# A change to a kernel

A Trainium2 kernel in raw Bass. Each change is traced through the code before it is run; then its result is given, and at the end why.

## The inputs

From the reference program:

~~~python
kernel_name = 'mk_sandwich_d1_jaxref_r8_e17496'
_drawn_inputs = setup_inputs
def setup_inputs(seed: int=0):
    np.random.seed(seed)
    _w = jnp.asarray
    def _L0_attn_setup():
        import math
        import jax, jax.numpy as jnp
        import numpy as np
        N_HEADS = 16
        D_EMBED = 128
        key = jax.random.key(seed)
        ks = jax.random.split(key, 5)
        b, l, d = (2, 256, D_EMBED)
        return {'x': jax.random.normal(ks[0], (b, l, d), dtype=jnp.float32), 'w_in': jax.random.normal(ks[1], (3 * d, d), dtype=jnp.float32) * 0.02, 'b_in': jax.random.normal(ks[2], (3 * d,), dtype=jnp.float32) * 0.02, 'w_out': jax.random.normal(ks[3], (d, d), dtype=jnp.float32) * 0.02, 'b_out': jax.random.normal(ks[4], (d,), dtype=jnp.float32) * 0.02}
    _L0_attn_in = _L0_attn_setup()
    def _L0_ffn_setup():
        import jax, jax.numpy as jnp
        import numpy as np
        E = 8
        K = 2
        D = 128
        H = 342
        B, S = (2, 256)
        def _moe_forward(x, centroid, Wg, bg, W1, b1, W2, b2):
            T = x.shape[0] * x.shape[1]
            xs = x.reshape(T, D)
            d2 = jnp.sum(xs * xs, axis=-1, keepdims=True) + jnp.sum(centroid * centroid, axis=-1)[None, :] - 2.0 * (xs @ centroid.T)
            dist = jnp.sqrt(jnp.maximum(d2, 1e-12))
            w, sel = jax.lax.top_k(dist, K)
            w = jax.nn.softmax(w.astype(jnp.float32), axis=1).astype(x.dtype)
            we = jnp.zeros((T, E), dtype=x.dtype).at[jnp.arange(T)[:, None], sel].add(w)
            out = jnp.zeros_like(xs)
            for e in range(E):
                h = jax.nn.silu(xs @ Wg[e] + bg[e]) * (xs @ W1[e] + b1[e])
                out = out + we[:, e:e + 1] * (h @ W2[e] + b2[e])
            return out.reshape(x.shape)
        key = jax.random.key(seed)
        ks = jax.random.split(key, 9)
        scale = 0.02
        return {'x': jax.random.normal(ks[0], (B, S, D), dtype=jnp.float32), 'centroid': jax.random.normal(ks[1], (E, D), dtype=jnp.float32), 'Wg': jax.random.normal(ks[2], (E, D, H), dtype=jnp.float32) * scale, 'bg': jnp.zeros((E, H), dtype=jnp.float32), 'W1': jax.random.normal(ks[3], (E, D, H), dtype=jnp.float32) * scale, 'b1': jnp.zeros((E, H), dtype=jnp.float32), 'W2': jax.random.normal(ks[4], (E, H, D), dtype=jnp.float32) * scale, 'b2': jnp.zeros((E, D), dtype=jnp.float32)}
    _L0_ffn_in = _L0_ffn_setup()
    _d = {'L0_attn_x': _L0_attn_in['x'], 'L0_attn_w_in': _L0_attn_in['w_in'], 'L0_attn_b_in': _L0_attn_in['b_in'], 'L0_attn_w_out': _L0_attn_in['w_out'], 'L0_attn_b_out': _L0_attn_in['b_out'], 'L0_ffn_centroid': _L0_ffn_in['centroid'], 'L0_ffn_Wg': _L0_ffn_in['Wg'], 'L0_ffn_bg': _L0_ffn_in['bg'], 'L0_ffn_W1': _L0_ffn_in['W1'], 'L0_ffn_b1': _L0_ffn_in['b1'], 'L0_ffn_W2': _L0_ffn_in['W2'], 'L0_ffn_b2': _L0_ffn_in['b2']}
    _x0 = _d['L0_attn_x']
    _d['L0_attn_x'] = jax.random.normal(jax.random.fold_in(jax.random.key(seed), 1), (8, 256, 128), dtype=_x0.dtype)
    del _x0
    return _d
def setup_inputs(seed=0):
    import zlib
    import numpy as np
    out = dict(_drawn_inputs(seed))
    spreads = {'L0_ffn_bg': (0.0, 0.293), 'L0_ffn_b1': (0.0, 0.282), 'L0_ffn_b2': (0.0, 0.1)}
    factors = {}
    for name, (base, spread) in spreads.items():
        noise = np.random.default_rng([zlib.crc32(name.encode()), seed]).standard_normal(out[name].shape)
        drawn = base * np.exp(spread * noise) if base else spread * noise
        out[name] = jnp.asarray(drawn.astype(out[name].dtype))
    for name, factor in factors.items():
        out[name] = (out[name] * factor).astype(out[name].dtype)
    return out
~~~

## The kernel

This version passes the check below. Parts that the changes do not touch are left out, as marked.

~~~python
import concourse.bass as bass
from concourse import mybir
from contextlib import ExitStack
def need(eng, sem, value):
    if isinstance(value, int) and value <= 0:
        return
    eng.wait_ge(sem, value)
def sandwich_layer(nc, x, w_qk, b_qk, w_v, b_v, w_o, b_o, cent, wg, bg, w1, b1, w2, b2, parts, head_rows,
                   ident_in, iota_in, out):
    fp32, fp32r, u32 = mybir.dt.float32, mybir.dt.float32r, mybir.dt.uint32
    ALU, ACT, AX = mybir.AluOpType, mybir.ActivationFunctionType, mybir.AxisListType
    NB, L, D = x.shape
    T = L // 128
    E, _, H = wg.shape
    HC = 3
    HP = H // HC
# ... lines 17 to 23 stand in the diff
    LAST = NB - 1
    ctx = ExitStack()
    with ctx:
        def sb(name, shape, dt=fp32):
            return ctx.enter_context(nc.sbuf_tensor(name, shape, dt))
        def sem(name):
            return ctx.enter_context(nc.semaphore(name))
        ident = sb("ident", [128, 128])
        iota = sb("iota", [128, T, E])
        part_sel = sb("part_sel", [128, 4])
        head_sel = sb("head_sel", [128, 4])
        wqk_sb = sb("wqk_sb", [128, QK, 128])
        bqk_raw = sb("bqk_raw", [128, QK])
# ... lines 37 to 45 left out
        w_raw = [sb(f"w_raw{i}", [128, E, H]) for i in range(2)]
        w_hi = [sb(f"w_hi{i}", [128, E, H], fp32r) for i in range(2)]
        w_lo = [sb(f"w_lo{i}", [128, E, H], fp32r) for i in range(2)]
        bg_sb = sb("bg_sb", [HP, E, HC])
        b1_sb = sb("b1_sb", [HP, E, HC])
        w2_sb = sb("w2_sb", [HP + 1, E, HC, D])
        half_pow = sb("half_pow", [128, T, E])
# ... lines 53 to 55 left out
        xnT = sb("xnT", [128, L])
        y_qk = sb("y_qk", [128, QK, L])
        y_sign = sb("y_sign", [128, QK, L], fp32r)
# ... lines 59 to 65 stand in the diff
        opt = sb("opt", [128, T, D])
        optT = sb("optT", [128, L])
        attn = sb("attn", [128, T, D])
        attn_n = sb("attn_n", [128, T, D])
        x1 = sb("x1", [128, 2, T, D])
# ... lines 71 to 78 left out
        dist_sq = sb("dist_sq", [128, T, E])
        dist = sb("dist", [128, T, E])
# ... lines 81 to 90 left out
        silu = sb("silu", [HP, 2, HC, L])
# ... lines 92 to 94 left out
        acc_n = sb("acc_n", [128, T, D])
        spare = sb("spare", [128, 1])
        out_sb = sb("out_sb", [128, 2, T, D])
        stats = {k: sb(f"stats_{k}", [128, T, 6]) for k in ("in", "attn", "mid", "moe")}
        mean_var = {k: sb(f"mean_var_{k}", [128, T, 2]) for k in ("in", "attn", "mid", "moe")}
        var_eps = {k: sb(f"var_eps_{k}", [128, T]) for k in ("in", "attn", "mid", "moe")}
        rstd = {k: sb(f"rstd_{k}", [128, T]) for k in ("in", "attn", "mid", "moe")}
        psum = ctx.enter_context(nc.psum_tensor("psum", [128, 8, 512], fp32))
# ... lines 103 to 115 stand in the diff
        fills = sem("fills")
        bqk_scaled = sem("bqk_scaled")
        cent_sq_done = sem("cent_sq_done")
        cent_ps_ready = sem("cent_ps_ready")
        cent_norm_done = sem("cent_norm_done")
        w_hi_done = sem("w_hi_done")
        w_lo_done = sem("w_lo_done")
# ... lines 123 to 126 left out
        xnT_ready = sem("xnT_ready")
        qk_ps = sem("qk_ps")
        qk_read = sem("qk_read")
        sign_ready = sem("sign_ready")
        part_ready = sem("part_ready")
        q_head_ready = sem("q_head_ready")
        v_ps = sem("v_ps")
        v_ready = sem("v_ready")
        scores_ready = sem("scores_ready")
        max_ready = sem("max_ready")
        exp_done = sem("exp_done")
# ... lines 138 to 149 left out
        x2T_ready = sem("x2T_ready")
# ... lines 151 to 153 left out
        dot_read = sem("dot_read")
        dist_step = sem("dist_step")
        dist_sq_ready = sem("dist_sq_ready")
        dist_ready = sem("dist_ready")
# ... lines 158 to 161 left out
        we_step = sem("we_step")
        we_ready = sem("we_ready")
        gu_ps = sem("gu_ps")
        silu_done = sem("silu_done")
        h_ready = sem("h_ready")
        y_ps = sem("y_ps")
        y_w_ready = sem("y_w_ready")
# ... lines 169 to 175 stand in the diff
            stage(1, 1)
            with eng.Fori(1, NB // 2 - 1) as r:
                stage(2 * r, 0)
                stage(2 * r + 1, 1)
            for s in range(NB - 2, NB + 2):
                stage(s, s % 2)
        def kind(s):
            if not isinstance(s, int):
                return True, True, True
            return s < NB, 1 <= s <= NB, s >= 2
# ... lines 186 to 207 stand in the diff
                need(sp, x1_ready, b - 1)
                sp.dma_start(x_sb[:, par, :, :],
                             x[bass.ds(b, 1), :, :].rearrange("b (t p) d -> p (b t) d", p=128)).then_inc(x_in[par], 16)
            def store(b, par):
# ... lines 212 to 217 stand in the diff
                store(2 * r - 2, 0)
                load(2 * r + 2, 0)
                store(2 * r - 1, 1)
# ... lines 221 to 228 stand in the diff
                for t in range(T):
                    last = nc.tensor.transpose(bank[:, t * 128:(t + 1) * 128], rows[:, t, :], ident[:, :])
                last.then_inc(done, 1)
            def project_transpose(b):
                need(pe, xn_ready, b + 1)
                transpose_rows(misc[0], xn, xnT_ps)
            def project_qk(b, i):
                pe.wait_ge(qk_read, 8 * b + 2 * (i - 1)) if i >= 2 else None
                for n in range(2):
                    last = nc.tensor.matmul(misc[(i + 1) % 2][:, n * L:(n + 1) * L], wqk_sb[:, 2 * i + n, :],
                                            xnT[:, :], start=True, stop=True)
                last.then_inc(qk_ps, 1)
            def project_v(b):
                pe.wait_ge(qk_read, 8 * b + 8)
                for t in range(T):
# ... lines 244 to 262 stand in the diff
                if e == 0:
                    pe.wait_ge(h_ready, E * b + E)
                if e % 2 == 0 and e >= 4:
                    pe.wait_ge(y_w_ready, (E // 2) * b + e // 2 - 1)
                for t in range(T):
                    for c in range(HC):
                        k = HP + (c == 0)
                        last = nc.tensor.matmul(y_bank(e // 2)[:, ((e % 2) * T + t) * D:((e % 2) * T + t + 1) * D],
                                                h_sb[0:k, e, c, t * 128:(t + 1) * 128], w2_sb[0:k, e, c, :],
                                                start=(c == 0), stop=(c == HC - 1))
# ... lines 273 to 283 stand in the diff
                for c in range(HC):
                    for m in range(2):
                        hi = w_hi[m][:, e, c * HP:(c + 1) * HP]
                        lo = w_lo[m][:, e, c * HP:(c + 1) * HP]
                        dst = bank[0:HP, (m * HC + c) * L:(m * HC + c + 1) * L]
                        nc.tensor.matmul(dst, hi, x2_hi[:, :], start=True, stop=False)
                        nc.tensor.matmul(dst, hi, x2_lo[:, :], start=False, stop=False)
                        last = nc.tensor.matmul(dst, lo, x2_hi[:, :], start=False, stop=True)
                last.then_inc(gu_ps, 1)
# ... lines 293 to 333 stand in the diff
                            pe.wait_ge(qk_read, 8 * (s + 1) + 6)
                        else:
                            pe.wait_ge(dot_read, s)
                        pe.wait_ge(opt_ready, s + 1)
                        transpose_rows(misc[1], opt, optT_ps)
                    if e == 3 and has_proj:
                        project_v(s + 1)
                    if e == 4 and has_scores:
                        pe.wait_ge(optT_ready, s + 1)
                        for t in range(T):
# ... lines 344 to 360 stand in the diff
            def evacuate_xnT(b):
                act.wait_ge(xnT_ps, b + 1)
                need(act, v_ps, b)
                nc.scalar.activation(xnT[:, :], misc[0][:, 0:L], ACT.Copy).then_inc(xnT_ready, 1)
            def evacuate_qk(b, i):
                act.wait_ge(qk_ps, 4 * b + i + 1)
                if i == 0:
                    need(act, part_ready, 2 * b)
                for n in range(2):
# ... lines 370 to 383 stand in the diff
                if e >= 2:
                    act.wait_ge(h_ready, E * b + e - 1)
# ... lines 386 to 430 stand in the diff
            def ln_stats(k, src, b):
                step, n = ln_step[k], 5
# ... lines 433 to 439 left out
                nc.vector.tensor_scalar(var_eps[k][:, :], mean_var[k][:, :, 1], EPS, None, ALU.add).then_inc(step, 1)
            def ln_scale(k, dst, src, b, done):
                dve.wait_ge(ln_rstd[k], b + 1)
                for t in range(T):
                    last = nc.vector.tensor_scalar(dst[:, t, :], src[:, t, :], mean_var[k][:, t, 0:1],
                                                   rstd[k][:, t:t + 1], ALU.subtract, ALU.mult)
                last.then_inc(done, 1)
            def norm_input_stats(b, par):
                dve.wait_ge(x_in[par], 16 * ((b - par) // 2 + 1) if isinstance(b, int) else (b - par) * 8 + 16)
                ln_stats("in", x_sb[:, par, :, :], b)
            def norm_input(b, par):
# ... lines 451 to 464 stand in the diff
            def take_v(b):
                dve.wait_ge(v_ps, b + 1)
# ... lines 467 to 478 stand in the diff
                dve.wait_ge(att_w_done, b + 1)
                dve.wait_ge(v_ready, b + 1)
                need(dve, optT_ps, b)
                nc.vector.tensor_tensor(opt[:, :, :].rearrange("p t (h d) -> p (t h) d", d=HD),
                                        v_sb[:, :, :].rearrange("p t (h d) -> p (t h) d", d=HD),
                                        att_w[:, :].unsqueeze(2).to_broadcast([128, T * NH, HD]),
                                        ALU.mult).then_inc(opt_ready, 1)
            def take_attn(b):
                dve.wait_ge(attn_ps, b + 1)
                nc.vector.tensor_tensor(attn[:, :, :], misc[1][:, 0:T * D].rearrange("p (t d) -> p t d", t=T),
                                        bo_sb[:, :].unsqueeze(1).to_broadcast([128, T, D]), ALU.add).then_inc(attn_ready, 1)
                dve.wait_ge(attn_ready, b + 1)
                ln_stats("attn", attn, b)
# ... lines 492 to 497 stand in the diff
            def norm_mid(b, par):
                need(dve, x2T_ps, b)
                ln_scale("mid", x2, x1[:, par, :, :], b, x2_ready)
                dve.wait_ge(x2_ready, b + 1)
                need(dve, dist_step, 2 * b)
                for t in range(T):
                    last = nc.vector.scalar_tensor_tensor(x2_junk[:, t, :], x2[:, t, :], 1.0, x2[:, t, :],
                                                          ALU.mult, ALU.mult, accum_out=x2_norm[:, t:t + 1])
                last.then_inc(x2_norm_done, 1)
            def split_x2(b):
                dve.wait_ge(x2T_ready, b + 1)
# ... lines 509 to 513 left out
            def square_distance(b):
                dve.wait_ge(dot_ps, b + 1)
                dve.wait_ge(x2_norm_done, b + 1)
                nc.vector.scalar_tensor_tensor(dot_d[:, :, :], misc[1][:, 0:T * E].rearrange("p (t e) -> p t e", t=T),
                                               -2.0, cent_norm[:, :, :], ALU.mult, ALU.add).then_inc(dot_read, 1)
# ... lines 519 to 523 left out
            def route(b, par):
                dve.wait_ge(dist_ready, b + 1)
                nc.vector.memset(spare[:, :], 0.0)
                for t in range(T):
                    nc.vector.max(top[:, t, :], dist[:, t, :]).then_inc(route_step, 1)
                dve.wait_ge(route_step, 6 * b + 2)
                nc.vector.tensor_tensor(delta[:, par, :], top[:, :, 1], top[:, :, 0], ALU.subtract).then_inc(delta_ready, 1)
                for t in range(T):
                    nc.vector.max_index(top_idx[:, t, :], top[:, t, :], dist[:, t, :]).then_inc(route_step, 1)
                dve.wait_ge(route_step, 6 * b + 4)
                nc.vector.tensor_copy(top_idf[:, :, :], top_idx[:, :, 0:2]).then_inc(route_step, 1)
                dve.wait_ge(route_step, 6 * b + 5)
                for k in range(2):
                    last = nc.vector.tensor_tensor(pick[:, par, k, :, :], iota[:, :, :],
                                                   top_idf[:, :, k:k + 1].to_broadcast([128, T, E]), ALU.is_equal)
                last.then_inc(route_step, 1)
            def expert_weights(b, par):
                dve.wait_ge(e_delta_ready, b + 1)
                nc.vector.tensor_scalar(den[:, :], e_delta[:, :], 1.0, None, ALU.add).then_inc(we_step, 1)
                dve.wait_ge(we_step, 4 * b + 1)
                nc.vector.reciprocal(w_top[:, 0, :], den[:, :]).then_inc(we_step, 1)
                dve.wait_ge(we_step, 4 * b + 2)
                nc.vector.tensor_tensor(w_top[:, 1, :], e_delta[:, :], w_top[:, 0, :], ALU.mult).then_inc(we_step, 1)
                dve.wait_ge(we_step, 4 * b + 3)
                dve.wait_ge(route_step, 6 * b + 6)
                for k in range(2):
                    last = nc.vector.tensor_tensor(w_pick[:, k, :, :], pick[:, par, k, :, :],
                                                   w_top[:, k, :].unsqueeze(2).to_broadcast([128, T, E]), ALU.mult)
                last.then_inc(we_step, 1)
# ... lines 553 to 562 stand in the diff
                last.then_inc(h_ready, 1)
            def weight_outputs(b, pair):
# ... lines 565 to 571 stand in the diff
                                        .to_broadcast([128, 2 * T, D]),
                                        ALU.mult).then_inc(y_w_ready, 1)
# ... lines 574 to 648 stand in the diff
            def ln_root(k, b):
                pool.wait_ge(ln_step[k], 5 * b + 5)
                nc.gpsimd.tensor_tensor(rstd[k][:, :], var_eps[k][:, :], rsqrt_pow[:, :], ALU.pow).then_inc(ln_rstd[k], 1)
# ... lines 652 to 667 stand in the diff
                        pool.wait_ge(acc_step, (E - 1) * b + 2 * pair - 1 + a)
                        nc.gpsimd.tensor_tensor(acc[:, :], acc[:, :], ya[a], ALU.add).then_inc(acc_step, 1)
            def stage(s, par):
# ... lines 671 to 692 stand in the diff
            nc.gpsimd.memset(h_sb[:, :, 0, :], 1.0).then_inc(fills, 1)
# ... lines 694 to 699 stand in the diff
def kernel(L0_attn_x, L0_attn_w_in, L0_attn_b_in, L0_attn_w_out, L0_attn_b_out, L0_ffn_centroid, L0_ffn_Wg, L0_ffn_bg,
           L0_ffn_W1, L0_ffn_b1, L0_ffn_W2, L0_ffn_b2):
# ... lines 702 to 716 left out
    iota = np.tile(np.arange(experts, dtype=np.float32), (128, 2, 1))
# ... lines 718 to 737 left out
~~~

## The check

Each version is built for the chip and then run in the instruction-level simulator with its race detector on. The run must end, and the outputs must be finite and agree with the reference within bounds. A version can fail by a data race, a semaphore race, a deadlock, NaN or inf, wrong values, a read of memory that it has not written, or a refusal by the build. The simulator fills memory that was never written with NaN and refuses most reads of bytes that still belong to an earlier tile. The race detector takes semaphore waits and drains, with what follows from them, as order. Queue order serves between TensorE's matmuls and transposes, except in the row-tile case below; on another engine it does not order a compute instruction's write after an earlier compute instruction's read, whatever the distance. It also counts as data races, when nothing orders them, two engines on one PSUM bank and 32-partition quadrant, reads included; two matmuls from different row tiles of one tiling mode into one bank and quadrant; and two Pool instructions in which different Q7 cores both read or both write the same 16 partitions, the cores being counted from each operand's start partition. A wait on an engine's compute instruction covers its earlier compute instructions. Most reads of SBUF or PSUM bytes last written under another tensor's name are refused, padding included.

## Change 1, to the kernel above

~~~diff
--- before.py
+++ after.py
@@ -17,7 +17,7 @@
     NH = 16
     HD = D // NH
     G = 4
-    SG = T * G
+    NU = NH * T // 2
     QK = 2 * G
     SCALE = float(HD) ** -0.5
     EPS = 1e-5
@@ -59,7 +59,7 @@
         qk_part = sb("qk_part", [128, QK, L], fp32r)
         q_head = sb("q_head", [128, G, 4, L], fp32r)
         v_sb = sb("v_sb", [128, T, D])
-        neg_max = sb("neg_max", [128, SG, 4])
+        neg_max = sb("neg_max", [128, NU, 2])
         row_sum = sb("row_sum", [128, T * NH])
         rec_sum = sb("rec_sum", [128, T * NH])
         att_w = sb("att_w", [128, T * NH])
@@ -103,13 +103,16 @@
         misc = [psum[:, 6, :], psum[:, 7, :]]
         def gu_bank(e):
             return psum[:, 3 * (e % 2):3 * (e % 2) + 3, :].rearrange("p a b -> p (a b)")
-        def score_bank(g):
-            return psum[:, 2 * (g % 2):2 * (g % 2) + 2, :].rearrange("p a b -> p (a b)")
+        def score_bank(u):
+            return psum[:, (0, 1, 3, 4)[u % 4], :]
         def y_bank(pair):
-            return psum[:, 4 + pair % 2, :]
+            return psum[:, 2 + 3 * (pair % 2), :]
         consts_in = sem("consts_in")
+        ident_in_sem = sem("ident_in_sem")
+        qk_w_in = sem("qk_w_in")
         proj_w_in = sem("proj_w_in")
-        moe_w_in = sem("moe_w_in")
+        w_raw_in = [sem("w_gate_in"), sem("w_up_in")]
+        moe_b_in = sem("moe_b_in")
         moe_w2_in = sem("moe_w2_in")
         x_in = [sem("x_in0"), sem("x_in1")]
         out_sent = [sem("out_sent0"), sem("out_sent1")]
@@ -169,7 +172,7 @@
         acc_step = sem("acc_step")
         acc_n_ready = sem("acc_n_ready")
         out_ready = sem("out_ready")
-        N_CONST, N_PROJ, N_MOE, N_W2 = 4 * 16, 7 * 16, 4 * 16, 2 * 16
+        N_CONST, N_QK, N_PROJ, N_MOE, N_W2 = 3 * 16, 2 * 16, 5 * 16, 2 * 16, 2 * 16
         block = ctx.enter_context(nc.Block())
         def stages(eng, stage):
             stage(0, 0)
@@ -186,22 +189,22 @@
         @block.sync
         def _(sp):
             sp.dma_start(x_sb[:, 0, :, :], x[0].rearrange("(t p) d -> p t d", p=128)).then_inc(x_in[0], 16)
-            sp.dma_start(ident[:, :], ident_in).then_inc(consts_in, 16)
+            sp.dma_start(ident[:, :], ident_in).then_inc(ident_in_sem, 16)
+            sp.dma_start(wqk_sb[:, :, :], w_qk).then_inc(qk_w_in, 16)
+            sp.dma_start(bqk_raw[:, :], b_qk).then_inc(qk_w_in, 16)
             sp.dma_start(part_sel[:, :], parts).then_inc(consts_in, 16)
             sp.dma_start(head_sel[:, :], head_rows).then_inc(consts_in, 16)
-            sp.dma_start(wqk_sb[:, :, :], w_qk).then_inc(proj_w_in, 16)
-            sp.dma_start(bqk_raw[:, :], b_qk).then_inc(proj_w_in, 16)
+            sp.dma_start(iota[:, :, :], iota_in).then_inc(consts_in, 16)
             sp.dma_start(wv_sb[:, :], w_v).then_inc(proj_w_in, 16)
             sp.dma_start(bv_sb[:, :], b_v).then_inc(proj_w_in, 16)
             sp.dma_start(x_sb[:, 1, :, :], x[1].rearrange("(t p) d -> p t d", p=128)).then_inc(x_in[1], 16)
             sp.dma_start(wo_sb[:, :], w_o).then_inc(proj_w_in, 16)
             sp.dma_start(bo_sb[:, :], b_o).then_inc(proj_w_in, 16)
             sp.dma_start(cent_sb[:, :], cent).then_inc(proj_w_in, 16)
-            sp.dma_start(iota[:, :, :], iota_in).then_inc(consts_in, 16)
-            sp.dma_start(w_raw[0][:, :, :], wg.rearrange("e d h -> d e h")).then_inc(moe_w_in, 16)
-            sp.dma_start(w_raw[1][:, :, :], w1.rearrange("e d h -> d e h")).then_inc(moe_w_in, 16)
-            sp.dma_start(bg_sb[:, :, :], bg).then_inc(moe_w_in, 16)
-            sp.dma_start(b1_sb[:, :, :], b1).then_inc(moe_w_in, 16)
+            sp.dma_start(w_raw[0][:, :, :], wg.rearrange("e d h -> d e h")).then_inc(w_raw_in[0], 16)
+            sp.dma_start(w_raw[1][:, :, :], w1.rearrange("e d h -> d e h")).then_inc(w_raw_in[1], 16)
+            sp.dma_start(bg_sb[:, :, :], bg).then_inc(moe_b_in, 16)
+            sp.dma_start(b1_sb[:, :, :], b1).then_inc(moe_b_in, 16)
             sp.dma_start(w2_sb[0:HP, :, :, :], w2.rearrange("e (c p) d -> p e c d", p=HP)).then_inc(moe_w2_in, 16)
             sp.dma_start(w2_sb[HP:HP + 1, :, 0, :], b2.rearrange("(a e) d -> a e d", a=1)).then_inc(moe_w2_in, 16)
             def load(b, par):
@@ -212,6 +215,7 @@
                 need(sp, out_ready, b + 1)
                 sp.dma_start(out[bass.ds(b, 1), :, :].rearrange("b (t p) d -> p (b t) d", p=128),
                              out_sb[:, par, :, :]).then_inc(out_sent[par], 16)
+                sp.wait_ge(out_sent[par], 8 * (b - par) + 16)
             load(2, 0)
             with sp.Fori(1, NB // 2 - 1) as r:
                 load(2 * r + 1, 1)
@@ -221,8 +225,6 @@
             load(LAST, 1)
             for b in range(NB - 4, NB):
                 store(b, b % 2)
-            sp.wait_ge(out_sent[0], 16 * NB // 2)
-            sp.wait_ge(out_sent[1], 16 * NB // 2)
         @block.tensor
         def _(pe):
             def transpose_rows(bank, rows, done):
@@ -244,19 +246,19 @@
                     last = nc.tensor.matmul(misc[0][:, t * D:(t + 1) * D], xnT[:, t * 128:(t + 1) * 128],
                                             wv_sb[:, :], start=True, stop=True)
                 last.then_inc(v_ps, 1)
-            def scores(s, gi):
-                t, g = gi // G, gi % G
-                if gi == 0:
+            def scores(s, u):
+                t, g, half = u // (2 * G), u // 2 % G, u % 2
+                if u == 0:
                     pe.wait_ge(part_ready, 2 * s + 2)
-                if t == 0:
+                if t == 0 and half == 0:
                     pe.wait_ge(q_head_ready, G * s + g + 1)
-                if gi < 2:
-                    need(pe, h_ready, E * (s - 2) + E - 1 + gi)
+                if u < 4:
+                    need(pe, h_ready, E * (s - 2) + E - 1 + u // 2)
                 else:
-                    pe.wait_ge(exp_done, SG * s + gi - 1)
-                for j in range(4):
-                    last = nc.tensor.matmul(score_bank(gi)[:, j * L:(j + 1) * L],
-                                            q_head[:, g, j, t * 128:(t + 1) * 128], qk_part[:, G + g, :],
+                    pe.wait_ge(exp_done, NU * s + u - 3)
+                for n in range(2):
+                    last = nc.tensor.matmul(score_bank(u)[:, n * L:(n + 1) * L],
+                                            q_head[:, g, 2 * half + n, t * 128:(t + 1) * 128], qk_part[:, G + g, :],
                                             start=True, stop=True)
                 last.then_inc(scores_ready, 1)
             def second_product(b, e):
@@ -273,11 +275,12 @@
                 if e % 2:
                     last.then_inc(y_ps, 1)
             def gate_up(b, e):
+                if e < 2:
+                    pe.wait_ge(exp_done, NU * (LAST + 1) if isinstance(b, int) and b == LAST
+                               else NU * (b + 2) - 2 + 2 * e)
+                    need(pe, y_w_ready, (E // 2) * b - 1 + e)
                 if e == 0:
                     pe.wait_ge(x2_lo_ready, b + 1)
-                    pe.wait_ge(exp_done, SG * NB if isinstance(b, int) and b == LAST else SG * (b + 2))
-                elif e == 1:
-                    need(pe, y_w_ready, (E // 2) * b)
                 if e >= 2:
                     pe.wait_ge(h_ready, E * b + e - 1)
                 bank = gu_bank(e)
@@ -293,41 +296,43 @@
             def stage(s, par):
                 has_scores, has_gu, has_y = kind(s)
                 has_proj = not isinstance(s, int) or s < LAST
-                for gi in range(SG):
+                for e in range(-2, E):
                     if has_scores:
-                        scores(s, gi)
-                    if has_y:
-                        second_product(s - 2, gi)
-                    if has_gu and gi == 1:
+                        for u in (2 * e + 4, 2 * e + 5):
+                            if u < NU:
+                                scores(s, u)
+                    if has_y and e >= 0:
+                        second_product(s - 2, e)
+                    if has_gu and e == 1:
                         pe.wait_ge(x2_ready, s)
                         if has_scores:
                             pe.wait_ge(v_ready, s + 1)
                         transpose_rows(misc[0], x2, x2T_ps)
-                    if has_gu and gi == 3:
+                    if has_gu and e == 4:
                         pe.wait_ge(x2T_ready, s)
                         for t in range(T):
                             last = nc.tensor.matmul(misc[1][:, t * E:(t + 1) * E], x2T[:, t * 128:(t + 1) * 128],
                                                     cent_sb[:, :], start=True, stop=True)
                         last.then_inc(dot_ps, 1)
+                    if has_proj and e == 5:
+                        need(pe, x2T_ready, s)
+                        if isinstance(s, int) and s == 0:
+                            pe.wait_ge(v_ready, 1)
+                        project_transpose(s + 1)
+                if has_proj:
+                    need(pe, dot_read, s)
+                    pe.wait_ge(xnT_ready, s + 2)
+                    project_qk(s + 1, 0)
+                    project_qk(s + 1, 1)
                 if isinstance(s, int) and s == 1:
-                    pe.wait_ge(w_lo_done, 2)
+                    pe.wait_ge(w_lo_done, 2 * E)
                     pe.wait_ge(moe_w2_in, N_W2)
-                if has_proj:
-                    need(pe, x2T_ready, s)
-                    if isinstance(s, int) and s == 0:
-                        pe.wait_ge(v_ready, 1)
-                    project_transpose(s + 1)
                 for e in range(E):
                     if has_gu:
                         gate_up(s - 1, e)
                     if e == 0 and has_proj:
-                        pe.wait_ge(xnT_ready, s + 2)
-                        need(pe, dot_read, s)
-                        project_qk(s + 1, 0)
-                        project_qk(s + 1, 1)
+                        project_qk(s + 1, 2)
                     if e == 1 and has_proj:
-                        project_qk(s + 1, 2)
-                    if e == 2 and has_proj:
                         project_qk(s + 1, 3)
                     if e == 2 and has_scores:
                         if has_proj:
@@ -344,17 +349,17 @@
                             last = nc.tensor.matmul(misc[1][:, t * D:(t + 1) * D], optT[:, t * 128:(t + 1) * 128],
                                                     wo_sb[:, :], start=True, stop=True)
                         last.then_inc(attn_ps, 1)
-            pe.wait_ge(consts_in, N_CONST)
+            pe.wait_ge(ident_in_sem, 16)
+            project_transpose(0)
+            pe.wait_ge(xnT_ready, 1)
+            pe.wait_ge(qk_w_in, N_QK)
+            for i in range(QK // 2):
+                project_qk(0, i)
             pe.wait_ge(proj_w_in, N_PROJ)
-            project_transpose(0)
+            project_v(0)
             pe.wait_ge(cent_sq_done, 1)
             pe.wait_ge(fills, 4)
             nc.tensor.matmul(misc[1][:, 0:E], ones[:, :], cent_sq[:, :], start=True, stop=True).then_inc(cent_ps_ready, 1)
-            pe.wait_ge(xnT_ready, 1)
-            pe.wait_ge(cent_norm_done, 2)
-            for i in range(QK // 2):
-                project_qk(0, i)
-            project_v(0)
             stages(pe, stage)
         @block.scalar
         def _(act):
@@ -370,14 +375,14 @@
                     g = 2 * i + n
                     nc.scalar.activation(y_qk[:, g, :], misc[(i + 1) % 2][:, n * L:(n + 1) * L], ACT.Identity,
                                          bias=bqk_sb[:, g:g + 1], scale=SCALE if g < G else 1.0).then_inc(qk_read, 1)
-            def exps(s, gi):
-                act.wait_ge(max_ready, SG * s + gi + 1)
-                if gi == 0:
+            def exps(s, u):
+                act.wait_ge(max_ready, NU * s + u + 1)
+                if u == 0:
                     need(act, att_w_done, s)
-                for j in range(4):
-                    tile = score_bank(gi)[:, j * L:(j + 1) * L]
-                    last = nc.scalar.activation(tile, tile, ACT.Exp, bias=neg_max[:, gi, j:j + 1],
-                                                accum_out=row_sum[:, gi * 4 + j:gi * 4 + j + 1])
+                for n in range(2):
+                    tile = score_bank(u)[:, n * L:(n + 1) * L]
+                    last = nc.scalar.activation(tile, tile, ACT.Exp, bias=neg_max[:, u, n:n + 1],
+                                                accum_out=row_sum[:, 2 * u + n:2 * u + n + 1])
                 last.then_inc(exp_done, 1)
             def gate_silu(b, e):
                 act.wait_ge(gu_ps, E * b + e + 1)
@@ -386,45 +391,47 @@
                 else:
                     need(act, h_ready, E * b + e - 1)
                 for c in range(HC):
-                    last = nc.scalar.activation(silu[:, e % 2, c, :], gu_bank(e)[0:HP, c * L:(c + 1) * L], ACT.Silu,
-                                                bias=bg_sb[:, e, c:c + 1])
-                last.then_inc(silu_done, 1)
+                    nc.scalar.activation(silu[:, e % 2, c, :], gu_bank(e)[0:HP, c * L:(c + 1) * L], ACT.Silu,
+                                                bias=bg_sb[:, e, c:c + 1]).then_inc(silu_done, 1)
             def stage(s, par):
                 has_scores, has_gu, has_y = kind(s)
                 has_proj = not isinstance(s, int) or s < LAST
                 if has_y:
                     act.wait_ge(delta_ready, s - 1)
-                    need(act, we_step, 4 * (s - 2))
                     nc.scalar.activation(e_delta[:, :], delta[:, par, :], ACT.Exp).then_inc(e_delta_ready, 1)
-                for gi in range(SG):
+                for u in range(NU):
                     if has_scores:
-                        exps(s, gi)
-                    if has_gu and gi == 2:
+                        exps(s, u)
+                    if has_gu and u == 7:
                         act.wait_ge(x2T_ps, s)
                         need(act, dot_ps, s - 1)
                         need(act, x2_lo_ready, s - 1)
                         nc.scalar.activation(x2T[:, :], misc[0][:, 0:L], ACT.Copy).then_inc(x2T_ready, 1)
+                    if has_proj and u == 14:
+                        evacuate_xnT(s + 1)
+                if isinstance(s, int) and s == 1:
+                    act.wait_ge(moe_b_in, N_MOE)
+                nc.scalar.preload_act_table(ACT.Silu)
                 if has_proj:
-                    evacuate_xnT(s + 1)
+                    evacuate_qk(s + 1, 0)
+                    evacuate_qk(s + 1, 1)
                 for e in range(E):
                     if has_gu:
                         gate_silu(s - 1, e)
                     if e == 0 and has_proj:
-                        evacuate_qk(s + 1, 0)
-                        evacuate_qk(s + 1, 1)
+                        evacuate_qk(s + 1, 2)
                     if e == 1 and has_proj:
-                        evacuate_qk(s + 1, 2)
-                    if e == 2 and has_proj:
                         evacuate_qk(s + 1, 3)
                     if e == 3 and has_scores:
                         act.wait_ge(optT_ps, s + 1)
                         need(act, attn_ps, s)
                         nc.scalar.activation(optT[:, :], misc[1][:, 0:L], ACT.Copy).then_inc(optT_ready, 1)
+                if not isinstance(s, int) or s <= NB:
+                    nc.scalar.preload_act_table(ACT.Exp)
             evacuate_xnT(0)
             act.wait_ge(bqk_scaled, 2)
             for i in range(QK // 2):
                 evacuate_qk(0, i)
-            act.wait_ge(moe_w_in, N_MOE)
             stages(act, stage)
         @block.vector
         def _(dve):
@@ -451,14 +458,11 @@
                 need(dve, xnT_ps, b)
                 ln_scale("in", xn, x_sb[:, par, :, :], b, xn_ready)
             def split_qk(b, side):
-                dve.wait_ge(qk_read, 8 * b + 4 * (side + 1))
                 grp = slice(G * side, G * side + G)
                 if side:
-                    need(dve, scores_ready, SG * b)
+                    need(dve, scores_ready, NU * b)
                 else:
                     need(dve, q_head_ready, G * b)
-                nc.vector.tensor_scalar(y_sign[:, grp, :], y_qk[:, grp, :], part_sel[:, 2 * side + 1:2 * side + 2],
-                                        None, ALU.mult).then_inc(sign_ready, 1)
                 dve.wait_ge(sign_ready, 2 * b + side + 1)
                 nc.vector.scalar_tensor_tensor(qk_part[:, grp, :], y_qk[:, grp, :], part_sel[:, 2 * side:2 * side + 1],
                                                y_sign[:, grp, :].bitcast(fp32), ALU.mult, ALU.add).then_inc(part_ready, 1)
@@ -467,12 +471,12 @@
                 need(dve, opt_ready, b)
                 nc.vector.tensor_tensor(v_sb[:, :, :], misc[0][:, 0:T * D].rearrange("p (t d) -> p t d", t=T),
                                         bv_sb[:, :].unsqueeze(1).to_broadcast([128, T, D]), ALU.add).then_inc(v_ready, 1)
-            def row_max(s, gi):
-                dve.wait_ge(scores_ready, SG * s + gi + 1)
-                nc.vector.tensor_reduce(neg_max[:, gi, :], score_bank(gi).rearrange("p (j m) -> p j m", j=4),
+            def row_max(s, u):
+                dve.wait_ge(scores_ready, NU * s + u + 1)
+                nc.vector.tensor_reduce(neg_max[:, u, :], score_bank(u).rearrange("p (n m) -> p n m", n=2),
                                         AX.X, ALU.max, negate=True).then_inc(max_ready, 1)
             def weight_values(b):
-                dve.wait_ge(exp_done, SG * (b + 1))
+                dve.wait_ge(exp_done, NU * (b + 1))
                 nc.vector.reciprocal(rec_sum[:, :], row_sum[:, :]).then_inc(rec_done, 1)
                 dve.wait_ge(rec_done, b + 1)
                 nc.vector.tensor_tensor(att_w[:, :], row_sum[:, :], rec_sum[:, :], ALU.mult).then_inc(att_w_done, 1)
@@ -492,6 +496,7 @@
             def add_attn(b, par):
                 ln_scale("attn", attn_n, attn, b, attn_n_ready)
                 dve.wait_ge(attn_n_ready, b + 1)
+                need(dve, out_ready, b - 1)
                 nc.vector.tensor_tensor(x1[:, par, :, :], x_sb[:, par, :, :], attn_n[:, :, :], ALU.add).then_inc(x1_ready, 1)
                 dve.wait_ge(x1_ready, b + 1)
                 ln_stats("mid", x1[:, par, :, :], b)
@@ -553,10 +558,10 @@
                 dve.wait_ge(we_step, 4 * b + 4)
                 nc.vector.tensor_tensor(we[:, :, :].rearrange("p e t -> p t e"), w_pick[:, 0, :, :], w_pick[:, 1, :, :], ALU.add).then_inc(we_ready, 1)
             def hidden(b, e):
-                dve.wait_ge(silu_done, E * b + e + 1)
                 if e == 0:
                     need(dve, y_ps, (E // 2) * b)
                 for c in range(HC):
+                    dve.wait_ge(silu_done, (E * b + e) * HC + c + 1)
                     last = nc.vector.scalar_tensor_tensor(h_sb[0:HP, e, c, :],
                                                           gu_bank(e)[0:HP, (HC + c) * L:(HC + c + 1) * L],
                                                           b1_sb[:, e, c:c + 1], silu[:, e % 2, c, :], ALU.add, ALU.mult)
@@ -565,7 +570,8 @@
                 dve.wait_ge(y_ps, (E // 2) * b + pair + 1)
                 if pair == 0:
                     dve.wait_ge(we_ready, b + 1)
-                need(dve, acc_step, (E - 1) * b + max(2 * pair - 3, 0))
+                if pair >= 2:
+                    dve.wait_ge(acc_step, (E - 1) * b + 2 * pair - 3)
                 nc.vector.tensor_tensor(y_w[:, pair % 2, :, :, :].rearrange("p a t d -> p (a t) d"),
                                         y_bank(pair).rearrange("p (a d) -> p a d", d=D),
                                         we[:, 2 * pair:2 * pair + 2, :].rearrange("p a t -> p (a t)").unsqueeze(2)
@@ -574,75 +580,75 @@
             def finish_stats(b):
                 dve.wait_ge(acc_step, (E - 1) * (b + 1))
                 ln_stats("moe", acc[:, :].rearrange("p (t d) -> p t d", t=T), b)
-            def finish(b, par):
-                need(dve, out_sent[par], (b - par) * 8)
+            def finish_scale(b, par):
+                need(dve, out_ready, b)
                 ln_scale("moe", acc_n, acc[:, :].rearrange("p (t d) -> p t d", t=T), b, acc_n_ready)
-                dve.wait_ge(acc_n_ready, b + 1)
-                nc.vector.tensor_tensor(out_sb[:, par, :, :], x1[:, par, :, :], acc_n[:, :, :], ALU.add)\
-                    .then_inc(out_ready, 1)
             def stage(s, par):
                 has_scores, has_gu, has_y = kind(s)
                 has_proj = not isinstance(s, int) or s < LAST
-                for gi in range(SG):
+                for u in range(NU):
                     if has_scores:
-                        row_max(s, gi)
-                    if has_y and gi == 0:
+                        row_max(s, u)
+                    if isinstance(s, int) and s == 0:
+                        split_weights(u % 2, u // 2)
+                    if has_gu and u == 2:
+                        norm_mid(s - 1, 1 - par)
+                    if has_y and u == 3:
                         expert_weights(s - 2, par)
-                    if has_y and gi % 2 and gi >= 1:
-                        weight_outputs(s - 2, gi // 2)
-                    if has_gu and gi == 2:
+                    if has_proj and u == 4:
+                        norm_input_stats(s + 1, 1 - par)
+                    if has_y and u in (6, 10, 14, 15):
+                        weight_outputs(s - 2, (6, 10, 14, 15).index(u))
+                    if has_proj and u == 8:
+                        norm_input(s + 1, 1 - par)
+                    if has_gu and u == 11:
                         split_x2(s - 1)
-                    if has_gu and gi == 4:
+                    if has_gu and u == 15:
                         square_distance(s - 1)
-                    if has_proj and gi == 5:
-                        norm_input_stats(s + 1, 1 - par)
-                    if has_proj and gi == 6:
-                        norm_input(s + 1, 1 - par)
                 if has_scores:
                     weight_values(s)
-                if isinstance(s, int) and s == 0:
-                    split_weights()
+                if isinstance(s, int) and s == 1:
+                    dve.wait_ge(moe_b_in, N_MOE)
                 for e in range(E):
                     if has_gu:
                         hidden(s - 1, e)
                     if e == 0 and has_y:
                         finish_stats(s - 2)
                     if e == 1 and has_y:
-                        finish(s - 2, par)
-                    if e == 1 and has_proj:
+                        finish_scale(s - 2, par)
+                    if e == 2 and has_proj:
                         split_qk(s + 1, 0)
-                    if e == 2 and has_gu:
-                        route(s - 1, 1 - par)
                     if e == 3 and has_proj:
                         split_qk(s + 1, 1)
                     if e == 4 and has_proj:
                         take_v(s + 1)
                     if e == 5 and has_scores:
                         take_attn(s)
+                    if e == 6 and has_gu:
+                        route(s - 1, 1 - par)
                     if e == 6 and has_scores:
                         add_attn(s, par)
-                    if e == 7 and has_scores:
-                        norm_mid(s, par)
-            def split_weights():
-                dve.wait_ge(moe_w_in, N_MOE)
-                for m in range(2):
-                    nc.vector.tensor_copy(w_hi[m][:, :, :], w_raw[m][:, :, :]).then_inc(w_hi_done, 1)
-                    dve.wait_ge(w_hi_done, m + 1)
-                    nc.vector.tensor_tensor(w_lo[m][:, :, :], w_raw[m][:, :, :], w_hi[m][:, :, :].bitcast(fp32),
-                                            ALU.subtract).then_inc(w_lo_done, 1)
+            def split_weights(m, e):
+                if e == 0:
+                    dve.wait_ge(w_raw_in[m], 16)
+                nc.vector.tensor_copy(w_hi[m][:, e, :], w_raw[m][:, e, :]).then_inc(w_hi_done, 1)
+                dve.wait_ge(w_hi_done, 2 * e + m + 1)
+                nc.vector.tensor_tensor(w_lo[m][:, e, :], w_raw[m][:, e, :], w_hi[m][:, e, :].bitcast(fp32),
+                                        ALU.subtract).then_inc(w_lo_done, 1)
             norm_input_stats(0, 0)
             norm_input(0, 0)
-            dve.wait_ge(proj_w_in, N_PROJ)
-            dve.wait_ge(consts_in, N_CONST)
+            dve.wait_ge(qk_w_in, N_QK)
             nc.vector.tensor_scalar(bqk_sb[:, 0:G], bqk_raw[:, 0:G], SCALE, None, ALU.mult).then_inc(bqk_scaled, 1)
             nc.vector.tensor_copy(bqk_sb[:, G:QK], bqk_raw[:, G:QK]).then_inc(bqk_scaled, 1)
+            dve.wait_ge(proj_w_in, N_PROJ)
             nc.vector.tensor_tensor(cent_sq[:, :], cent_sb[:, :], cent_sb[:, :], ALU.mult).then_inc(cent_sq_done, 1)
+            dve.wait_ge(consts_in, N_CONST)
+            split_qk(0, 0)
+            split_qk(0, 1)
+            take_v(0)
             dve.wait_ge(cent_ps_ready, 1)
             for t in range(T):
                 nc.vector.tensor_copy(cent_norm[:, t, :], misc[1][:, 0:E]).then_inc(cent_norm_done, 1)
-            split_qk(0, 0)
-            split_qk(0, 1)
-            take_v(0)
             stages(dve, stage)
         @block.gpsimd
         def _(pool):
@@ -652,16 +658,28 @@
             def mask_heads(b, g):
                 pool.wait_ge(part_ready, 2 * b + 1)
                 if g == 0:
-                    need(pool, scores_ready, SG * b)
+                    need(pool, scores_ready, NU * b)
                 nc.gpsimd.tensor_tensor(q_head[:, g, :, :],
                                         qk_part[:, g, :].bitcast(fp32).unsqueeze(1).to_broadcast([128, 4, L]),
                                         head_sel[:, :].unsqueeze(2).to_broadcast([128, 4, L]),
                                         ALU.mult).then_inc(q_head_ready, 1)
+            def sign_qk(b, side):
+                pool.wait_ge(qk_read, 8 * b + 4 * (side + 1))
+                need(pool, part_ready, 2 * b)
+                grp = slice(G * side, G * side + G)
+                nc.gpsimd.tensor_tensor(y_sign[:, grp, :], y_qk[:, grp, :],
+                                        part_sel[:, 2 * side + 1:2 * side + 2].unsqueeze(2)
+                                        .to_broadcast([128, G, L]), ALU.mult).then_inc(sign_ready, 1)
+            def add_moe(b, par):
+                pool.wait_ge(acc_n_ready, b + 1)
+                if isinstance(b, int):
+                    need(pool, out_sent[par], (b - par) * 8)
+                nc.gpsimd.tensor_tensor(out_sb[:, par, :, :], x1[:, par, :, :], acc_n[:, :, :], ALU.add)\
+                    .then_inc(out_ready, 1)
             def accumulate(b, pair):
                 pool.wait_ge(y_w_ready, (E // 2) * b + pair + 1)
                 ya = [y_w[:, pair % 2, a, :, :].rearrange("p t d -> p (t d)") for a in range(2)]
                 if pair == 0:
-                    need(pool, acc_n_ready, b)
                     nc.gpsimd.tensor_tensor(acc[:, :], ya[0], ya[1], ALU.add).then_inc(acc_step, 1)
                 else:
                     for a in range(2):
@@ -671,22 +689,32 @@
                 has_scores, has_gu, has_y = kind(s)
                 has_proj = not isinstance(s, int) or s < LAST
                 for pair in range(E // 2):
+                    if has_proj and pair == 0:
+                        ln_root("in", s + 1)
                     if has_y:
                         accumulate(s - 2, pair)
-                    if pair == 2 and has_gu:
-                        pool.wait_ge(dist_step, 2 * s)
-                        nc.gpsimd.tensor_tensor(dist[:, :, :], dist_sq[:, :, :], half_pow[:, :, :], ALU.pow)\
-                            .then_inc(dist_ready, 1)
-                    if pair == 2 and has_proj:
-                        ln_root("in", s + 1)
                 if has_y:
                     ln_root("moe", s - 2)
                 if has_proj:
-                    for g in range(G):
-                        mask_heads(s + 1, g)
+                    sign_qk(s + 1, 0)
+                if has_y:
+                    add_moe(s - 2, par)
+                if has_proj:
+                    sign_qk(s + 1, 1)
+                    mask_heads(s + 1, 0)
+                if has_gu:
+                    pool.wait_ge(dist_step, 2 * s)
+                    nc.gpsimd.tensor_tensor(dist[:, :, :], dist_sq[:, :, :], half_pow[:, :, :], ALU.pow)\
+                        .then_inc(dist_ready, 1)
                 if has_scores:
                     ln_root("attn", s)
+                if has_proj:
+                    mask_heads(s + 1, 1)
+                if has_scores:
                     ln_root("mid", s)
+                if has_proj:
+                    mask_heads(s + 1, 2)
+                    mask_heads(s + 1, 3)
             nc.gpsimd.memset(rsqrt_pow[:, :], -0.5).then_inc(fills, 1)
             nc.gpsimd.memset(half_pow[:, :, :], 0.5).then_inc(fills, 1)
             nc.gpsimd.memset(ones[:, :], 1.0).then_inc(fills, 1)
@@ -694,6 +722,8 @@
             pool.wait_ge(fills, 2)
             ln_root("in", 0)
             pool.wait_ge(consts_in, N_CONST)
+            sign_qk(0, 0)
+            sign_qk(0, 1)
             for g in range(G):
                 mask_heads(0, g)
             stages(pool, stage)
~~~

### Trace

1. The hunks, in order.
- `SG` gives way to `NU = NH*T//2 = 16`.
- `neg_max` becomes [128,16,2], the same size as before.
- `score_bank(u)` is one bank of (0,1,3,4), and `y_bank` is 2 or 5.
- The input semaphores are split: ident, qk, w_raw, moe_b.
- The DMA order changes, and `store` now waits for its own DMA.
- `scores`, `gate_up` and the PE stage order are re-threaded by half units.
- `exps` uses 2 tiles. `silu_done` now counts once per `c`. Table preloads are added.
- The sign product moves from DVE to Pool (`sign_qk`), and the final add moves to Pool (`add_moe`).
- `add_attn` gains an `out_ready` wait, and `norm_mid` moves one stage later.
- `hidden` waits per `c`, and `split_weights` goes per expert.
- The DVE, Pool and prologue orders change.

2. Do score units overwrite each other? u=4 goes to bank 0 and waits `exp_done >= 16s+1`, so u=0 is finished. u=15 goes to bank 4 and waits 16s+12, so u=11 is finished. At s=2, u=0..3 wait `h_ready` 7,7,8,8: expert 6 used banks 0-2 and expert 7 used banks 3-5, so both are free. At s=1 the `need` value is -1 or 0 and is skipped. There u=0 waits `part_ready >= 4`, and DVE issues that second `split_qk(1,1)` after `weight_values(0)` has waited `exp_done >= 16`. Closed.

3. `row_sum` columns are `2*u+n`. With u = 8t+2g+half this is 16t+4g+2half+n, the old layout. `neg_max` reuse in the next stage follows `weight_values`, which waits for every exp. Both hold.

4. Does `gate_up` meet scores or y? In stage s, b=s-1. e=0 waits `exp_done >= 16(s+1)-2`, so u=12 and 13 (banks 0,1) are done. e=1 waits 16(s+1), covering banks 3 and 4. For b=LAST the value is 16*8, the full total. y pair 2 sits in bank 2: e=0 waits `y_w_ready >= 4b-1`, which is pairs 0..2 of b-1. e=1 waits 4b, freeing bank 5. `second_product` e=0 waits `h_ready >= 8b+8` before it enters bank 2. These hold.

5. Prologue: `misc[0]` gets the transpose, and `xnT_ready` covers its read before `project_qk(0,1)` writes there. `project_v(0)` waits `qk_read >= 8`, so the ones matmul finds `misc[1]` free. `project_qk(1,0)` later overwrites `misc[1]` after the `cent_norm` read. Its wait on `xnT_ready >= 2` depends on DVE's `norm_input(1)`, issued after that read, and a wait on an engine's compute instruction covers its earlier compute instructions. Closed.

6. `add_moe` omits the `out_sent` wait inside the loop. Could Pool overwrite `out_sb[par]` during the store of b-2? `finish_scale(b)` follows DVE's `norm_input_stats(b+3)`, which waits for load b+3. SP issues load b+3 only after `store(b-1)` has waited for its DMA, hence after b-2's store too. Pool waits `acc_n_ready` after that. Ordered. `x1[par]` reuse is held by `need(dve, out_ready, b - 1)`, which means the add for b-2 is done.

7. Is there a cycle between DVE and Pool? In stage s Pool runs ln_root in, accumulates, ln_root moe, sign 0, add_moe, sign 1, mask 0, dist pow, ln_root attn. DVE runs finish_stats and finish_scale at e=0,1, split sides at e=2,3, take_attn at e=5, route and add_attn at e=6. sign 1 needs `qk_read` 8b+8, which ACT supplies after e=1, and that needs only h_ready of earlier experts. The mask needs the side 0 split at e=2. `dist_step` comes from `square_distance` at u=15. No cycle appears. ln_root mid is consumed by `norm_mid` in the next stage.

8. Weights: Pool's `part_sel` and `iota` reads follow `N_CONST = 48`, three DMAs. QK is 2 DMAs, PROJ 5 (wv, bv, wo, bo, cent) and MOE 2. The counts agree. `w_lo_done` reaches 16 from 16 split calls, matching `2 * E`. `bg_sb` is waited for by ACT and `b1_sb` by DVE at s=1.

9. The silu hand-off. ACT runs, for c in 0..2, `gu_bank(e)[0:HP, c * L:(c + 1) * L]` with `.then_inc(silu_done, 1)` on each. DVE runs `dve.wait_ge(silu_done, (E * b + e) * HC + c + 1)` and then reads `gu_bank(e)[0:HP, (HC + c) * L:(HC + c + 1) * L]`. For the SBUF tile `silu[:, e % 2, c, :]` the count is exact: b=0, e=0 gives 1, 2, 3 and the last expert gives 22, 23, 24. Do the PSUM reads share a bank?

10. L=256 and a bank is 512 fp32 columns, so each bank holds two tiles. For e=0:
- bank 0: gate c=0 (0..255), gate c=1 (256..511)
- bank 1: gate c=2 (512..767), up c=0 (768..1023)
- bank 2: up c=1, up c=2

DVE's c=0 reads columns 768..1023 of bank 1 once `silu_done >= 1`, with only ACT's c=0 finished. ACT's c=2 reads columns 512..767 of the same bank, partitions 0..113, the same quadrants.

11. Does anything order the two? ACT's waits in `gate_silu(b, e)` precede its c loop and concern `gu_ps` and an older `h_ready`; none depends on `hidden(b, e)`. DVE's c=0 has only the count of 1, which ACT's first activation satisfies. The old code waited for `last.then_inc(silu_done, 1)`, so all three silu reads preceded every DVE read; that cover is gone. The Trainium skill's PSUM page states that ScalarE and VectorE reading one bank and quadrant together collide, even on disjoint columns and with reads on both sides. The same pair recurs in bank 4 for odd experts. First occurrence: stage 1, expert 0.

12. DVE c=1 in bank 2 has no ACT reader, and c=2 waits for all three. The conflict is confined to c=0 against ACT's c=2, but it occurs for every expert.

13. Weighing: waits and counts elsewhere hold and no value error or cycle was found. The unordered two-engine access to one PSUM bank is present on every schedule, whatever the timing, and is met in the first gated stage. A data race report is expected.

Verdict before the run: it fails with a data race (chance of passing: 4 in 100).

### Result

The version failed with a data race.

~~~text
PsumBankConflict: PSUM bank conflict (core 0): DVE READ(psum) and the earlier Activation READ(psum) both use PSUM bank 1, partitions 0-31, and nothing orders them: the earlier instruction is Activation instruction #92 and engine DVE is only synchronized with Activation instructions through #90.
Prior Instruction I-2212 : ACT Activation out=[dt.float32@silu_set+512:[[1536, 114], [1, 256]]] in=[dt.float32@psum_set+512:[[4096, 114], [1, 256]], dt.float32@bg_sb_set+2:[[24, 114], [1, 1]], 1, 0] func=ActivationFunctionType.Silu  update:S[silu_done]++1
Current Instruction I-3142 : DVE TensorScalarPtr wait:S[silu_done]>=1 out=[dt.float32@h_sb_set:[[6144, 114], [1, 256]]] in=[dt.float32@psum_set+768:[[4096, 114], [1, 256]], dt.float32@b1_sb_set:[[24, 114], [1, 1]], dt.float32@silu_set:[[1536, 114], [1, 256]]] op0=AluOpType.add reverse0=False op1=AluOpType.mult reverse1=False apply_transpose=False is_tensor_scalar_addr=False is_scalar_tensor_tensor=True is_tensor_tensor_scan=False negate_second_output=False 
~~~

## Trying a fix

Steps 10 and 11 found this fault. In the message, Activation #92 reads `psum_set+512`, gate c=2 in bank 1; DVE reads `psum_set+768`, up c=0, after `silu_done>=1`, which covers only #90. The repair tried here orders that pair: processing c=2 first on both engines keeps the hand-off per tile.

~~~diff
--- before.py
+++ after.py
@@ -391,5 +391,5 @@
                 else:
                     need(act, h_ready, E * b + e - 1)
-                for c in range(HC):
+                for c in (2, 0, 1):
                     nc.scalar.activation(silu[:, e % 2, c, :], gu_bank(e)[0:HP, c * L:(c + 1) * L], ACT.Silu,
                                                 bias=bg_sb[:, e, c:c + 1]).then_inc(silu_done, 1)
@@ -561,6 +561,6 @@
                 if e == 0:
                     need(dve, y_ps, (E // 2) * b)
-                for c in range(HC):
-                    dve.wait_ge(silu_done, (E * b + e) * HC + c + 1)
+                for i, c in enumerate((2, 0, 1)):
+                    dve.wait_ge(silu_done, (E * b + e) * HC + i + 1)
                     last = nc.vector.scalar_tensor_tensor(h_sb[0:HP, e, c, :],
                                                           gu_bank(e)[0:HP, (HC + c) * L:(HC + c + 1) * L],
~~~

ACT reads bank 1 first, then only bank 0. DVE starts in bank 2, enters bank 1 at the second count, and returns to bank 2 at the third; odd experts follow the same pattern in banks 3 to 5. Counts stay three per expert, and `h_ready` still follows the third wait. The remaining risk is another fault hidden behind the first report, in the re-threaded stages or left-out lines; the printed waits appear to cover the reuses. Chance of passing: 86 in 100.

The patched version passed the check.

The run confirms that taking c=2 first on both engines orders the shared bank, and the rest of the version passes with it; it was not run on a chip. The patch cures the fault. It keeps one count per tile and gives up only the ascending tile order, not the overlap of `silu` with `hidden`. The printed lines show no other place to mend.

## Why change 1 failed

The deciding rule is in the message and in the Trainium skill's PSUM page: two engines on one bank and quadrant conflict where nothing orders their accesses, even with two reads of disjoint columns.

Before the change one increment followed all three silu reads, and `hidden` waited for it before its c loop.

A chip is exposed as well: where the two reads overlap in time, that page gives `PSUM_COLLISION` and mostly wrong data for readers.

The trace in hindsight. The verdict before the run was right, and steps 10 and 11 decided it. Step 8 has a slip that does not bear on the verdict: it lists `iota` with Pool's reads, but Pool reads `part_sel` and `head_sel`, and `iota` is read by DVE in `route`, also behind a wait for `N_CONST`. Step 7 has another: the evacuations that raise `qk_read` need more than `h_ready` of earlier experts. ACT also waits for `gu_ps` and `qk_ps`, and PE reaches those matmuls only after its waits for `exp_done`, `y_w_ready` and `x2_lo_ready`. The last `weight_outputs` behind `y_w_ready` waits for Pool's `acc_step`, but Pool runs its accumulates before `sign_qk`, so that chain closes no cycle. The order argument in step 6 recounts correctly: load b+3 follows the awaited store of b-1. The first run stopped at the bank conflict and left that step, the bank reuse in steps 2 and 4 and the cycle check in step 7 open. The patched version leaves those lines as they were and passed, so the check found no race or deadlock there. Step 7's remark that `dist_step` comes from `square_distance` rests on left-out lines (519 to 523); the deciding steps did not rest on any.

To carry over. When one wait for a whole group is split into a wait per piece, map every piece of both engines to its PSUM bank and quadrant. A count that is exact for the SBUF tile can still leave two engines' reads of one bank unordered.
